# Applying the edge weights in the three weighted propagation layers: the Vector engine's one-hot tiles, the tensor engine's chunk sums and their waits

A Trainium2 kernel in raw Bass, reviewed for correctness before it was run.

## The reference

~~~python
import numpy as np
import jax
import jax.numpy as jnp
def _softmax(x, axis=-1):
    return jax.nn.softmax(x, axis=axis)
def _gelu(x):
    return jax.nn.gelu(x, approximate=True)
def _silu(x):
    return jax.nn.silu(x)
def _sigmoid(x):
    return jax.nn.sigmoid(x)
def _layernorm(x, axis=-1, eps=1e-05):
    m = jnp.mean(x, axis=axis, keepdims=True)
    v = jnp.var(x, axis=axis, keepdims=True)
    return (x - m) / jnp.sqrt(v + eps)
def _scatter_add(tgt, idx, src, axis=0):
    return tgt.at[idx].add(src)
def _segment_sum(src, seg, n):
    return jax.ops.segment_sum(src, seg, n)
kernel_name = 'mk_gnn_resnorm_d2_gnn_r32_095706'
def setup_inputs(seed: int=0):
    np.random.seed(seed)
    _w = jnp.asarray
    def _rec_inputs():
        import jax
        import jax.numpy as jnp
        _gk = jax.random.key(seed)
        x = -2.644e-07 + 0.002 * jax.random.normal(jax.random.fold_in(_gk, 1), (15625, 64), jnp.float32)
        src = jax.random.randint(jax.random.fold_in(_gk, 2), (250000,), 0, 15625, jnp.int32)
        dst = jnp.minimum((15625 * jax.random.uniform(jax.random.fold_in(_gk, 3), (250000,)) ** 2.0).astype(jnp.int32), 499999)
        _o = jnp.argsort(dst, stable=True)
        src = src[_o]
        dst = dst[_o]
        edge_weight = jax.random.uniform(jax.random.fold_in(_gk, 13), (250000,), jnp.float32, 0.0, 0.999999)
        return (x, src, dst, edge_weight)
    x, src, dst, edge_weight = _rec_inputs()
    def _L0_gnn_setup():
        import jax, jax.numpy as jnp
        import numpy as np
        N_USERS = 9375
        N_ITEMS = 6250
        N = N_USERS + N_ITEMS
        E = 1250000
        DIM = 64
        N_LAYERS = 3
        key = jax.random.key(seed)
        k1, k2, k3 = jax.random.split(key, 3)
        bound = float(np.sqrt(6.0 / (N + DIM)))
        embedding = jax.random.uniform(k1, (N, DIM), dtype=jnp.float32, minval=-bound, maxval=bound)
        edge_index = jax.random.randint(k2, (2, E), 0, N, dtype=jnp.int64)
        edge_weight = jax.random.uniform(k3, (E,), dtype=jnp.float32)
        return {'embedding': embedding, 'edge_index': edge_index, 'edge_weight': edge_weight}
    _L0_gnn_all = _L0_gnn_setup()
    _L0_gnn_in = {k: v for k, v in _L0_gnn_all.items() if k in ()}
    del _L0_gnn_all
    def _L1_gnn_setup():
        import jax, jax.numpy as jnp
        import numpy as np
        N_NODES = 50000
        N_EDGES = 25000
        IN_FEATS = 64
        H_FEATS = 64
        def _sage_conv(h, src, dst, W_self, W_neigh, b, n_nodes):
            agg = jax.ops.segment_sum(h[src], dst, num_segments=n_nodes)
            deg = jax.ops.segment_sum(jnp.ones_like(dst, dtype=h.dtype), dst, num_segments=n_nodes)
            agg = agg / jnp.maximum(deg, 1.0)[:, None]
            return h @ W_self + agg @ W_neigh + b
        key = jax.random.key(seed)
        ks = jax.random.split(key, 8)
        x = jax.random.normal(ks[0], (N_NODES, IN_FEATS), dtype=jnp.float32)
        src = jax.random.randint(ks[1], (N_EDGES,), 0, N_NODES, dtype=jnp.int64)
        dst = jax.random.randint(ks[2], (N_EDGES,), 0, N_NODES, dtype=jnp.int64)
        s1 = 1.0 / np.sqrt(IN_FEATS)
        s2 = 1.0 / np.sqrt(H_FEATS)
        W_self1 = jax.random.normal(ks[3], (IN_FEATS, H_FEATS), dtype=jnp.float32) * s1
        W_neigh1 = jax.random.normal(ks[4], (IN_FEATS, H_FEATS), dtype=jnp.float32) * s1
        b1 = jnp.zeros((H_FEATS,), dtype=jnp.float32)
        W_self2 = jax.random.normal(ks[5], (H_FEATS, H_FEATS), dtype=jnp.float32) * s2
        W_neigh2 = jax.random.normal(ks[6], (H_FEATS, H_FEATS), dtype=jnp.float32) * s2
        b2 = jnp.zeros((H_FEATS,), dtype=jnp.float32)
        return {'x': x, 'src': src, 'dst': dst, 'W_self1': W_self1, 'W_neigh1': W_neigh1, 'b1': b1, 'W_self2': W_self2, 'W_neigh2': W_neigh2, 'b2': b2}
    _L1_gnn_all = _L1_gnn_setup()
    _L1_gnn_in = {k: v for k, v in _L1_gnn_all.items() if k in ('W_self1', 'W_neigh1', 'b1', 'W_self2', 'W_neigh2', 'b2')}
    del _L1_gnn_all
    return {'x': x, 'src': src, 'dst': dst, 'edge_weight': edge_weight, 'L1_gnn_W_self1': _L1_gnn_in['W_self1'], 'L1_gnn_W_neigh1': _L1_gnn_in['W_neigh1'], 'L1_gnn_b1': _L1_gnn_in['b1'], 'L1_gnn_W_self2': _L1_gnn_in['W_self2'], 'L1_gnn_W_neigh2': _L1_gnn_in['W_neigh2'], 'L1_gnn_b2': _L1_gnn_in['b2']}
def reference(x, src, dst, edge_weight, L1_gnn_W_self1, L1_gnn_W_neigh1, L1_gnn_b1, L1_gnn_W_self2, L1_gnn_W_neigh2, L1_gnn_b2):
    import jax
    import jax.numpy as jnp
    def _L0_gnn_ref(embedding, edge_index, edge_weight):
        import jax, jax.numpy as jnp
        import numpy as np
        N_USERS = 9375
        N_ITEMS = 6250
        N = N_USERS + N_ITEMS
        E = 1250000
        DIM = 64
        N_LAYERS = 3
        row, col = (edge_index[0], edge_index[1])
        x = embedding
        acc = embedding
        for _ in range(N_LAYERS):
            msgs = edge_weight[:, None] * x[row]
            x = jax.ops.segment_sum(msgs, col, num_segments=N)
            acc = acc + x
        return acc / jnp.float32(N_LAYERS + 1)
    def _L1_gnn_ref(x, src, dst, W_self1, W_neigh1, b1, W_self2, W_neigh2, b2):
        import jax, jax.numpy as jnp
        import numpy as np
        N_NODES = 50000
        N_EDGES = 25000
        IN_FEATS = 64
        H_FEATS = 64
        def _sage_conv(h, src, dst, W_self, W_neigh, b, n_nodes):
            agg = jax.ops.segment_sum(h[src], dst, num_segments=n_nodes)
            deg = jax.ops.segment_sum(jnp.ones_like(dst, dtype=h.dtype), dst, num_segments=n_nodes)
            agg = agg / jnp.maximum(deg, 1.0)[:, None]
            return h @ W_self + agg @ W_neigh + b
        n = x.shape[0]
        h = _sage_conv(x, src, dst, W_self1, W_neigh1, b1, n)
        h = jax.nn.relu(h)
        h = _sage_conv(h, src, dst, W_self2, W_neigh2, b2, n)
        return h
    edge_index = jnp.stack([src, dst])
    x = _layernorm(x + _L0_gnn_ref(x, edge_index, edge_weight), axis=-1)
    x = _layernorm(x + _L1_gnn_ref(x, src, dst, L1_gnn_W_self1, L1_gnn_W_neigh1, L1_gnn_b1, L1_gnn_W_self2, L1_gnn_W_neigh2, L1_gnn_b2), axis=-1)
    return x
_drawn_inputs = setup_inputs
def setup_inputs(seed=0):
    import zlib
    import numpy as np
    out = dict(_drawn_inputs(seed))
    spreads = {'L1_gnn_b1': (0.0, 0.1), 'L1_gnn_b2': (0.0, 0.1)}
    factors = {}
    for name, (base, spread) in spreads.items():
        noise = np.random.default_rng([zlib.crc32(name.encode()), seed]).standard_normal(out[name].shape)
        drawn = base * np.exp(spread * noise) if base else spread * noise
        out[name] = jnp.asarray(drawn.astype(out[name].dtype))
    for name, factor in factors.items():
        out[name] = (out[name] * factor).astype(out[name].dtype)
    return out
~~~

## The kernel before

This version passed the check below.

Parts that the change does not touch are left out, as marked.

~~~python
from contextlib import ExitStack
import numpy as np
import concourse.bass as bass
from concourse import mybir
F32 = mybir.dt.float32
I32 = mybir.dt.int32
U16 = mybir.dt.uint16
BF16 = mybir.dt.bfloat16
ALU = mybir.AluOpType
ACT = mybir.ActivationFunctionType
AX = mybir.AxisListType
P = 128
N, D, E = 15625, 64, 250000
LIGHT, SAGE = 3, 2
LAYERS = LIGHT + SAGE
EPS = 1e-5
DB = 4
G = -(-N // (P * DB)) * DB
NB = G
WHOLE = N // P
NPAD = G * P
ROWS = -(-E // P)
FULL = E // P
LAST = E - FULL * P
CH = 16
EXTRAS, HEAD = 128, 128
ITEMS = ROWS + EXTRAS
CHUNKS = ITEMS // CH
TAIL = ITEMS - CHUNKS * CH
RSETS = -(-ROWS // P)
SETS = -(-ITEMS // P)
SLOTS = SETS * P
RING = 128
RCH = RING // CH
IDX = 4
GROUP, BANKS = 4, 4
AHEAD = GROUP * BANKS
GROUPS = CHUNKS * (CH // GROUP) + 1
BITS = 7
COUNT_P, COUNT_F = 125, E // 125
STARTS = EXTRAS + 1
EXTRAS_AT = 6
NOWHERE = 1 << 20
STEPS = G // DB
Q = 4
PART = [0, 48, 88, 112, G]
assert HEAD == P and EXTRAS == P and NB <= EXTRAS and HEAD % CH == 0 and SETS == RSETS + 1 and RSETS % 4 == 0
assert CHUNKS % 2 == 0 and 0 < TAIL <= GROUP and EXTRAS_AT < RCH and AHEAD == CH and RING % GROUP == 0
assert G <= 1 << BITS and GROUP * BITS < 31 and SLOTS % GROUP == 0 and RCH % 2 == 0
assert STEPS % 2 == 1 and CHUNKS >= 4 * STEPS
XNODES = 3
TOTAL = 2
def used(q):
    return sum(CH if c < CHUNKS else TAIL for c in range(q, CHUNKS + 1, RCH)) * 16
def build_program(nc, x, src, dst, edge_weight, w_self1, w_neigh1, b1, w_self2, w_neigh2, b2, out):
    table = [x] + [nc.dram_tensor(f"table{l}", (NPAD, D), F32, kind="Internal").ap() for l in range(1, LAYERS)]
    table_p = [None] + [t.rearrange("(p g) d -> p g d", p=P) for t in table[1:]]
    edges = nc.dram_tensor("edges", (ROWS, 3 * P), I32, kind="Internal").ap()
    edges_a = edges.rearrange("r (a e) -> r a e", a=3)
    by_block = nc.dram_tensor("by_block", (3 * E, 1), I32, kind="Internal").ap()
    by_block_a = by_block.rearrange("(a e) o -> a (e o)", a=3)
    ctx = ExitStack()
    with ctx:
        def sb(name, shape, dt=F32):
            return ctx.enter_context(nc.sbuf_tensor(name, shape, dt))
        def ps(name, shape, dt=F32):
            return ctx.enter_context(nc.psum_tensor(name, shape, dt))
        def sem(name):
            return ctx.enter_context(nc.semaphore(name))
# ... lines 70 to 75 left out
        edge_c = sb("edge_c", [P, 2, CH, 2])
        msg = sb("msg", [P, RING, D + 1])
        hot = sb("hot", [P, AHEAD, P])
        ident = sb("ident", [P, P])
        ones = sb("ones", [P, P])
# ... lines 81 to 116 left out
        RS = RSETS * P
# ... lines 118 to 131 left out
        unsorted_i = sb("unsorted_i", [1, 1], I32)
        before = hot[:, 0, 0:P]
        reached = hot[:, 1, 0:NB + 1]
        inside = hot[:, 2, 0:NB]
        filled_to = hot[:, 3, 0:NB]
        rank = hot[:, 4, 0:NB]
        place = hot[:, 5, 0:1]
        dst_e = hot[:, 5, 1:2]
        lists_at = hot[:, 5, 4:7]
        edge_e = hot[:, 6, 0:3].bitcast(I32)
        place_i = hot[:, 7, 0:3].bitcast(I32)
        iota_p = ps("iota_p", [P, P])
        sums = [ps(f"sums{i}", [P, 512]) for i in range(BANKS)]
# ... lines 145 to 166 left out
        idx_ready = sem("idx_ready")
        landed = [sem(f"landed{q}") for q in range(RCH)]
        cols_in = sem("cols_in")
        hots_ready = sem("hots_ready")
# ... lines 171 to 187 left out
        def if_unsorted(eng):
            eng.wait_ge(order_known, 1)
            return eng.If(eng.value_load(unsorted_i[0:1, 0:1], min_val=0, max_val=E) > 0)
        def each_row(eng, body):
            with eng.Fori(0, FULL) as r:
# ... lines 193 to 195 left out
        def _(sp):
            sp.dma_start(dst_i, dst.rearrange("(p f) -> p f", p=COUNT_P)).then_inc(dst_in, 16)
            sp.dma_start(next_dst[0:COUNT_P - 1, :], dst.rearrange("(p f) -> p f", p=COUNT_P)[1:COUNT_P, 0:1],
                         allow_slow_non_contiguous=True).then_inc(next_in, 16)
            def load_rows(a, list_, signal):
                r1 = (RSETS - 1) * P
# ... lines 202 to 261 left out
        def _(pool):
# ... lines 263 to 291 left out
            def index_chunk(layer, c, q):
                nc.gpsimd.tensor_copy(index[:, q % IDX, :], (src_t[:, :] if layer else src_x)[:, bass.ds(c * CH, CH)]
                                      ).then_inc(idx_ready, 1)
            def gather_chunk(layer, c, q, first=False, n=CH):
                pool.wait_ge(idx_ready, c + (layer * (CHUNKS + 1) + 1))
                if n == CH and not (first and q < IDX - 1):
                    before = (q + 1 - IDX) % RCH
                    pool.wait_ge(landed[before], (c + 1 - IDX - before) * (16 * CH // RCH) + (layer * used(before) + 16 * CH))
                if n == CH:
                    index_chunk(layer, c + 1, q + 1)
                for j in range(n):
                    if j % GROUP == 0:
                        if not first:
                            pool.wait_ge(bank_done, c * (CH // GROUP) + (layer * GROUPS + j // GROUP + 1 - RING // GROUP))
                        pool.sem_inc(paced, 1)
                    pool.indirect_dma_start(msg[:, q * CH + j, 0:D], None, table[layer],
                                            bass.IndirectOffsetOnAxis(index[:, q % IDX, j:j + 1], axis=0)
                                            ).then_inc(landed[q], 16)
            for l in range(LAYERS):
                if l:
                    pool.wait_ge(layer_in, l * Q * 16)
                else:
                    pool.wait_ge(src_tab, 1)
                index_chunk(l, 0, 0)
                for q in range(RCH):
# ... lines 317 to 320 left out
                        pool.indirect_dma_start(extra, None, edges, bass.IndirectOffsetOnAxis(extra_row[:, :], axis=0)).then_inc(extra_in, 16)
                    if l == 0 and q == RCH - 1:
                        pool.wait_ge(src_tab, 2 * RSETS // 4 + 2)
                    gather_chunk(l, q, q, first=True)
                with pool.Fori(1, CHUNKS // RCH) as turn:
                    for q in range(RCH):
                        gather_chunk(l, turn * RCH + q, q)
                for c in range(CHUNKS // RCH * RCH, CHUNKS):
                    gather_chunk(l, c, c % RCH)
                gather_chunk(l, CHUNKS, CHUNKS % RCH, n=TAIL)
                if l >= LIGHT:
                    half = l - LIGHT
                    if half == 0:
                        pool.wait_ge(degrees_known, 1)
                    pool.wait_ge(added, (l + 1) * ITEMS + AHEAD)
                    def means(n, h):
                        pool.wait_ge(mean_turned, n + (half * STEPS + 1))
                        gs = bass.ds(n * DB, DB)
                        pool.tensor_tensor(mean[:, h, :].rearrange("p (g d) -> p g d", g=DB), nodes[:, half, gs, :],
                                           rdeg[:, gs].unsqueeze(2).to_broadcast([P, DB, D]), ALU.mult).then_inc(mean_ready, 1)
                    steps(pool, means)
        @block.tensor
        def _(pe):
            pe.wait_ge(falls_set, 1)
            nc.tensor.matmul(stage[2][:, 0:2], ones[:, :], falls[:, :], start=True, stop=True).then_inc(falls_sum, 1)
            with if_unsorted(pe):
                pe.wait_ge(sort_count, 1)
                nc.tensor.matmul(stage[0][:, 0:NB + 1], ones[:, :], count[:, 0:NB + 1], start=True, stop=True).then_inc(ranked, 1)
                pe.wait_ge(before_set, 2)
                def rank_edges(r, n):
                    pe.wait_ge(inside_set, r + 1)
                    nc.tensor.matmul(stage[0][0:n, 0:NB], before[0:n, 0:n], inside[0:n, :], start=True, stop=True)
                    nc.tensor.matmul(stage[1][:, 0:NB], ones[0:n, :], inside[0:n, :], start=True, stop=True).then_inc(ranked, 1)
                each_row(pe, rank_edges)
            pe.wait_ge(ident_set, 2)
            for four in range(2 * RSETS // 4):
                if four % (RSETS // 4) == 0:
                    pe.wait_ge(src_done, 1 + four // (RSETS // 4))
                rows_f = src_f if four < RSETS // 4 else high.bitcast(F32)
                if four >= 2:
                    pe.wait_ge(src_tab, four - 1)
                for k in range(4):
                    c = (four % (RSETS // 4) * 4 + k) * P
                    tr = nc.tensor.transpose(stage[four % 2][:, k * P:(k + 1) * P], rows_f[:, c:c + P], ident[:, :])
                tr.then_inc(src_T, 1)
            for two in range(RSETS // 2):
                pe.wait_ge(rel_done, 1)
                if two >= BANKS:
                    pe.wait_ge(tab_done, two - BANKS + 1)
                for k in range(2):
                    nc.tensor.transpose(sums[two % BANKS][:, k * 2 * P:k * 2 * P + P], dst_rel[:, two * 2 + k, :], ident[:, :])
                    tr = nc.tensor.transpose(sums[two % BANKS][:, k * 2 * P + P:(k + 1) * 2 * P], rows[:, 2, two * 2 + k, :].bitcast(F32), ident[:, :])
                tr.then_inc(rel_T, 1)
            pe.wait_ge(regs_ready, 1)
            nc.tensor.transpose(stage[2][0:SETS, 0:P], regs_f[:, :], ident[:, :]).then_inc(regs_T, 1)
            pe.wait_ge(counted, 1)
            for k in range(2):
                nc.tensor.matmul(stage[0][0:EXTRAS, EXTRAS + k:EXTRAS + k + 1], count[:, k * EXTRAS:(k + 1) * EXTRAS], ones[:, 0:1], start=True, stop=True)
            nc.tensor.matmul(stage[0][0:1, 0:EXTRAS], ones[:, 0:1], count[:, EXTRAS:2 * EXTRAS], start=True, stop=True).then_inc(rows_known, 1)
            pe.wait_ge(extra_done, 1)
            for a in range(4):
                tr = nc.tensor.transpose(stage[1][:, a * EXTRAS:(a + 1) * EXTRAS],
                                         extra[:, 2 * P:3 * P].bitcast(F32) if a == 3 else extra_f[:, a, :], ident[0:EXTRAS, 0:EXTRAS])
            tr.then_inc(extra_T, 1)
            def sum_chunk(layer, width, c, q, n=CH, weighted=False):
                i = c * CH + layer * ITEMS
                if weighted:
                    pass
                elif n == CH:
                    pe.wait_ge(landed[q], (c - q) * (16 * CH // RCH) + (layer * used(q) + 16 * CH))
                else:
                    pe.wait_ge(landed[q], layer * used(q) + used(q))
                for j in range(n):
                    k = j // GROUP
                    if j % GROUP == 0:
                        pe.wait_ge(added, i + (j + GROUP))
                        pe.wait_ge(hots_ready, c * (CH // GROUP) + (layer * GROUPS + k + 1))
                    mm = nc.tensor.matmul(sums[k][:, j % GROUP * width:(j % GROUP + 1) * width], hot[:, j, :],
                                          msg[:, q * CH + j, 0:width], start=True, stop=True)
                    if j % GROUP == GROUP - 1 or j == n - 1:
                        mm.then_inc(bank_done, 1)
            def sum_layer(layer, width):
                with pe.Fori(0, CHUNKS // RCH) as turn:
                    for q in range(RCH):
                        sum_chunk(layer, width, turn * RCH + q, q, weighted=True)
                for c in range(CHUNKS // RCH * RCH, CHUNKS):
                    sum_chunk(layer, width, c, c % RCH, weighted=True)
                sum_chunk(layer, width, CHUNKS, CHUNKS % RCH, n=TAIL, weighted=True)
            def turn_self(l, n):
                pe.wait_ge(own_ready, n + (l * STEPS + 1))
                for two in range(DB // 2):
                    tr = nc.tensor.transpose(stage[0][:, two * P:(two + 1) * P], own[:, two * P:(two + 1) * P], ident[:, :])
                tr.then_inc(self_turned, 1)
            def product_self(l, n):
                pe.wait_ge(self_copied, n + (l * STEPS + 1))
                pe.wait_ge(self_out, n + (l * STEPS + 1))
                nc.tensor.matmul(stage[2][:, 0:DB * D], ones[0:1, :], bias[:, l, :, :].rearrange("p g d -> p (g d)"),
                                 start=True, stop=False)
                if l == 1:
                    nc.tensor.matmul(stage[2][:, 0:DB * D], ident[:, :],
                                     nodes[:, TOTAL, bass.ds(n * DB, DB), :].rearrange("p g d -> p (g d)"),
                                     start=False, stop=False)
                for two in range(DB // 2):
                    mm = nc.tensor.matmul(stage[2][:, two * P:(two + 1) * P], turned[:, 0, two * P:(two + 1) * P],
                                          weights[:, l, 0, :], start=False, stop=two == DB // 2 - 1)
                mm.then_inc(self_done, 1)
            def sage_layer(l, width):
                layer = LIGHT + l
                def step(n, q):
                    for k in range(4):
                        sum_chunk(layer, width, n * 4 + k, q + k)
                    product_self(l, n)
                turn_self(l, 0)
                with pe.Fori(0, STEPS // 2) as two:
                    step(two * 2, 0)
                    turn_self(l, two * 2 + 1)
                    step(two * 2 + 1, 4)
                    turn_self(l, two * 2 + 2)
                step(STEPS - 1, (STEPS - 1) % 2 * 4)
                for c in range(4 * STEPS, CHUNKS):
                    sum_chunk(layer, width, c, c % RCH)
                sum_chunk(layer, width, CHUNKS, CHUNKS % RCH, n=TAIL)
            def dense(l):
                def turn_over(n, h):
                    t = n + l * STEPS
                    pe.wait_ge(mean_ready, t + 1)
                    pe.wait_ge(mean_copied, t + 1)
                    for two in range(DB // 2):
                        tr = nc.tensor.transpose(stage[h][:, two * P:(two + 1) * P], mean[:, h, two * P:(two + 1) * P], ident[:, :])
                    tr.then_inc(mean_turned, 1)
                def product(n, h):
                    t = n + l * STEPS
                    pe.wait_ge(mean_copied, t + 3)
                    pe.wait_ge(dense_out, t + 1)
                    for two in range(DB // 2):
                        mm = nc.tensor.matmul(sums[h][:, two * P:(two + 1) * P], turned[:, h, two * P:(two + 1) * P],
                                              weights[:, l, 1, :], start=True, stop=True)
                    mm.then_inc(dense_done, 1)
                turn_over(0, 0)
                with pe.Fori(0, STEPS // 2) as two:
                    turn_over(two * 2 + 1, 1)
                    product(two * 2, 0)
                    turn_over(two * 2 + 2, 0)
                    product(two * 2 + 1, 1)
                product(STEPS - 1, 0)
            with pe.Fori(0, LIGHT) as l:
                sum_layer(l, D)
            pe.wait_ge(par_in, 16 * 2 * (4 + DB))
            pe.wait_ge(normed, Q)
            sage_layer(0, D + 1)
            dense(0)
            pe.wait_ge(hidden_ready, STEPS)
# ... lines 473 to 475 left out
        def _(act):
            def node_row(n):
                return nodes[:, n, :, :].rearrange("p g d -> p (g d)")
            def clear(n):
                nc.scalar.activation(node_row(n), zero[:, 0:1].to_broadcast([P, G * D]), ACT.Copy).then_inc(cleared, 1)
            def src_columns(n):
                to = (src_x if n < RSETS // 4 else src_t[:, :])
                act.wait_ge(src_T, n + 1)
                if n % (RSETS // 4) == 0:
                    nc.scalar.activation(to[:, 0:P], stage[n % 2][:, 0:P], ACT.Copy)
                    nc.scalar.activation(to[:, 2 * P:5 * P], stage[n % 2][:, P:4 * P], ACT.Copy).then_inc(src_tab, 1)
                else:
                    c = n % (RSETS // 4) * 512 + P
                    nc.scalar.activation(to[:, c:c + 512], stage[n % 2][:, :], ACT.Copy).then_inc(src_tab, 1)
            for n in range(2 * RSETS // 4):
                src_columns(n)
            for two in range(RSETS // 2):
                act.wait_ge(rel_T, two + 1)
                to = edge_t[:, :, :].rearrange("p (k c) a -> p k a c", c=P)
                nc.scalar.activation(to[:, two * 2 + 1:two * 2 + 3] if two else to[:, 0:3:2],
                                     sums[two % BANKS][:, :].rearrange("p (k a c) -> p k a c", k=2, a=2), ACT.Copy).then_inc(tab_done, 1)
            act.wait_ge(regs_T, 1)
# ... lines 498 to 519 left out
            def take_own(l, n):
                if not isinstance(n, int) or n:
                    act.wait_ge(self_turned, n + l * STEPS)
                nc.scalar.activation(own[:, :].rearrange("p (g d) -> p g d", g=DB),
                                     nodes[:, XNODES if l else TOTAL, bass.ds(n * DB, DB), :], ACT.Copy).then_inc(own_ready, 1)
            def copy_self(l, n):
                act.wait_ge(self_turned, n + (l * STEPS + 1))
# ... lines 527 to 563 left out
            for l in range(LAYERS):
# ... lines 565 to 570 left out
                if l == 0:
                    act.wait_ge(bounds_known, 1)
                    act.wait_ge(idx_ready, CHUNKS + 1)
                    clear(1)
                if l in (1, 2):
# ... lines 576 to 578 left out
                if l < LIGHT - 1:
                    for q in range(Q):
                        if q < Q - 1:
                            upto = act.value_load(done_by_i[0:1, PART[q + 1] - 1:PART[q + 1]], min_val=0, max_val=ITEMS)
                            act.wait_ge(added, upto + (l * ITEMS + AHEAD))
                        else:
                            act.wait_ge(added, (l + 1) * ITEMS + AHEAD)
                        act.dma_start(table_p[l + 1][:, PART[q]:PART[q + 1], :],
# ... lines 587 to 595 left out
        def _(dve):
# ... lines 597 to 604 left out
            nc.vector.memset(degree[:, :], 0.0)
            nc.vector.memset(msg[:, :, D:D + 1], 1.0)
            link(nc.vector.memset(count[:, :], 0.0))
            link(nc.vector.memset(count[0:COUNT_P, NB:NB + 1], float(COUNT_F)))
# ... lines 609 to 625 left out
            with if_unsorted(dve):
                sorted_ = [0]
                def step(ins, base=None):
                    sorted_[0] += 1
                    ins.then_inc(sort_chain, 1)
                    dve.wait_ge(sort_chain, sorted_[0] if base is None else base + sorted_[0])
                with dve.Fori(1, NB) as b:
                    nc.vector.tensor_scalar(below, dst_f, starts[0:COUNT_P, bass.ds(b, 1)], None, ALU.is_lt, ALU.add,
# ... lines 634 to 643 left out
                def place_edges(r, n):
# ... lines 645 to 652 left out
                    step(nc.vector.tensor_tensor(rank[0:n, :], filled_to[0:n, :], stage[0][0:n, 0:NB], ALU.add), base)
                    step(nc.vector.tensor_tensor(rank[0:n, :], rank[0:n, :], inside[0:n, :], ALU.mult), base)
                    step(nc.vector.tensor_reduce(place[0:n, :], rank[0:n, :], AX.X, ALU.add), base)
                    step(nc.vector.tensor_tensor(filled_to, filled_to, stage[1][:, 0:NB], ALU.add), base)
                    step(nc.vector.tensor_scalar(rank[0:n, 0:3], lists_at[0:n, :], place[0:n, :], None, ALU.add), base)
                    dve.wait_ge(row_sorted, r + 1)
                    step(nc.vector.tensor_copy(place_i[0:n, :], rank[0:n, 0:3]), base)
                    dve.sem_inc(placed, 1)
                    assert sorted_[0] == per_row
                each_row(dve, place_edges)
                dve.wait_ge(resorted, 16 * 15)
            dve.wait_ge(rows_in, 16 * 9)
            nc.vector.tensor_copy(src_f, src_rows).then_inc(src_done, 1)
            nc.vector.tensor_scalar(low, src_rows, P - 1, None, ALU.bitwise_and).then_inc(src_split, 1)
            nc.vector.tensor_scalar(high, src_rows, 7, None, ALU.arith_shift_right).then_inc(src_split, 1)
            dve.wait_ge(src_split, 2)
            nc.vector.scalar_tensor_tensor(high.bitcast(F32), low, float(G), high, ALU.mult, ALU.add).then_inc(src_done, 1)
            link(nc.vector.tensor_scalar(block_of[:, :], rows[:, 1, :, 0], 7, None, ALU.arith_shift_right))
            link(nc.vector.tensor_scalar(first_dst[:, :], block_of[:, :], float(P), None, ALU.mult))
            nc.vector.tensor_tensor(dst_rel, rows[:, 1, :, :], first_dst[:, :].unsqueeze(2).to_broadcast([P, RSETS, P]),
                                    ALU.subtract).then_inc(rel_done, 1)
            dve.wait_ge(item_set, 2)
            nc.vector.tensor_scalar(regs_f[:, 0:1], block_of[:, 0:1], float(NB - 1), None, ALU.min)
            nc.vector.tensor_scalar(regs_f[:, 2:SETS], block_of[:, 1:RSETS], float(NB - 1), None, ALU.min)
            nc.vector.tensor_scalar(regs_f[:, 1:2], lane_i[:, :], float(NB - 1), None, ALU.min).then_inc(regs_ready, 1)
            link(nc.vector.tensor_scalar(lane_first[:, :], lane_i[:, :], float(P), None, ALU.mult))
            for k, e in enumerate((P - 1, 0)):
                link(nc.vector.tensor_tensor(before_start[k], starts[:, 1:STARTS].unsqueeze(2).to_broadcast([P, EXTRAS, RSETS]),
                                             rows[:, 1, :, e].unsqueeze(1).to_broadcast([P, EXTRAS, RSETS]), ALU.is_gt))
                link(nc.vector.tensor_reduce(count[:, k * EXTRAS:(k + 1) * EXTRAS], before_start[k], AX.X, ALU.add))
            dve.sem_inc(counted, 1)
            dve.wait_ge(iota_set, 1)
            nc.vector.tensor_copy(iota_p[:, :], iota_i)
            dve.wait_ge(regs_copied, 1)
            link(nc.vector.tensor_copy(regs_four, regs_i[:, 0::GROUP]))
            for k in range(1, GROUP):
                link(nc.vector.scalar_tensor_tensor(regs_four, regs_i[:, k::GROUP], k * BITS, regs_four,
                                                    ALU.logical_shift_left, ALU.bitwise_or))
            dve.sem_inc(regs_packed, 1)
            dve.wait_ge(rows_known, 1)
            link(nc.vector.tensor_copy(extra_row[:, :], stage[0][0:EXTRAS, EXTRAS:EXTRAS + 1]))
            dve.sem_inc(extra_known, 1)
            link(nc.vector.tensor_copy(extra_rows[:, :], stage[0][0:EXTRAS, EXTRAS:EXTRAS + 2]))
            link(nc.vector.tensor_tensor(extra_first[:, :], extra_rows[:, 0:1], extra_rows[:, 1:2], ALU.is_equal))
            link(nc.vector.tensor_scalar(extra_first[:, :], extra_first[:, :], -float(NOWHERE), None, ALU.mult))
            link(nc.vector.tensor_tensor(extra_first[:, :], extra_first[:, :], lane_first[:, :], ALU.add))
            link(nc.vector.tensor_scalar(done_by[:, :], stage[0][0:1, 0:EXTRAS], float(EXTRAS), float(HEAD + EXTRAS), ALU.add, ALU.max))
            nc.vector.tensor_copy(done_by_i[:, :], done_by[:, :]).then_inc(bounds_known, 1)
            dve.wait_ge(extra_in, 16)
            low_x, high_x = extra_f[:, 3, :].bitcast(I32), extra_f[:, 4, :].bitcast(I32)
            nc.vector.tensor_copy(extra_f[:, 0, :], extra[:, 0:P])
            nc.vector.tensor_scalar(low_x, extra[:, 0:P], P - 1, None, ALU.bitwise_and)
            link(nc.vector.tensor_scalar(high_x, extra[:, 0:P], 7, None, ALU.arith_shift_right))
            nc.vector.scalar_tensor_tensor(extra_f[:, 1, :], low_x, float(G), high_x, ALU.mult, ALU.add)
            link(nc.vector.tensor_scalar(extra_f[:, 2, :], extra[:, P:2 * P], extra_first[:, :], None, ALU.subtract))
            dve.sem_inc(extra_done, 1)
            dve.wait_ge(tab_done, RSETS // 2 + 1)
            dve.wait_ge(regs_in, 16)
            dve.wait_ge(total_set, 1)
            def columns(layer, chunk, h):
                nc.vector.tensor_copy(edge_c[:, h, :, :], edge_t[:, bass.ds(chunk * CH, CH), :]).then_inc(cols_in, 1)
                dve.wait_ge(cols_in, chunk + (layer * (CHUNKS + 1) + 1))
            def one_hots(q, k, n):
                dst_rel = edge_c[:, q % 2, k * GROUP:k * GROUP + n, 0]
                return nc.vector.tensor_tensor(hot[:, k * GROUP:k * GROUP + n, :], iota_p[:, :].unsqueeze(1).to_broadcast([P, n, P]),
                                               dst_rel.unsqueeze(2).to_broadcast([P, n, P]), ALU.is_equal)
            def weigh(layer, c, q, k, n):
                if k == 0:
                    dve.wait_ge(landed[q], (c - q) * (16 * CH // RCH) + (layer * used(q) + 16 * CH) if n == GROUP else
                                layer * used(q) + used(q))
                m = msg[:, q * CH + k * GROUP:q * CH + k * GROUP + n, 0:D]
                w = edge_c[:, q % 2, k * GROUP:k * GROUP + n, 1]
                return nc.vector.tensor_tensor(m, m, w.unsqueeze(2).to_broadcast([P, n, D]), ALU.mult)
            def add_layer(layer, to, weighted, degrees=False):
                width = D + 1 if degrees else D
                flat = nodes[:, :, :, :].rearrange("p l g d -> p (l g) d")
                def load(c, k):
                    return nc.values_load_multi_w_load_instructions(
                        item_regs[0:1, bass.ds(c * (CH // GROUP) + k, 1)], engines=[mybir.EngineType.DVE],
                        min_val=0, max_val=(1 << GROUP * BITS) - 1,
                        skip_runtime_bounds_check_because="four blocks, seven bits each, by construction")[1][0]
                def add(c, j, four):
                    group = (four >> j % GROUP * BITS) & ((1 << BITS) - 1)
                    dve.wait_ge(added, c * CH + (layer * ITEMS + AHEAD + j))
                    got = sums[j // GROUP][:, j % GROUP * width:(j % GROUP + 1) * width]
                    if degrees:
                        d = degree[:, bass.ds(group, 1)]
                        nc.vector.tensor_tensor(d, d, got[:, D:D + 1], ALU.add).then_inc(deg_added, 1)
                    s = flat[:, bass.ds(group + to * G, 1), :]
                    nc.vector.tensor_tensor(s, s, got[:, 0:D].unsqueeze(1), ALU.add).then_inc(added, 1)
                def chunk(c, q, n, upcoming):
                    for k in range(-(-n // GROUP)):
                        four = load(c, k)
                        if k == 0 and upcoming:
                            columns(layer, c + 1, (q + 1) % 2)
                        dve.wait_ge(bank_done, c * (CH // GROUP) + (layer * GROUPS + k + 1))
                        ahead = max(min(GROUP, upcoming - k * GROUP), 0)
                        for j in range(min(GROUP, n - k * GROUP)):
                            add(c, k * GROUP + j, four)
                            if ahead and j == 0:
                                made = one_hots(q + 1, k, ahead)
                            if ahead and j == 1 and weighted:
                                made = weigh(layer, c + 1, (q + 1) % RCH, k, ahead)
                            if ahead and j == weighted:
                                made.then_inc(hots_ready, 1)
                columns(layer, 0, 0)
                for k in range(CH // GROUP):
                    made = one_hots(0, k, GROUP)
                    if weighted:
                        made = weigh(layer, 0, 0, k, GROUP)
                    made.then_inc(hots_ready, 1)
                with dve.Fori(0, CHUNKS // RCH) as turn:
                    for q in range(RCH):
                        chunk(turn * RCH + q, q, CH, CH)
                for c in range(CHUNKS // RCH * RCH, CHUNKS):
                    chunk(c, c % RCH, CH, CH if c + 1 < CHUNKS else TAIL)
                chunk(CHUNKS, CHUNKS % RCH, TAIL, 0)
                dve.wait_ge(added, (layer + 1) * ITEMS + AHEAD)
            with dve.Fori(0, LIGHT - 1) as l:
                dve.wait_ge(cleared, l + 1)
                add_layer(l, l, True)
                nc.vector.tensor_tensor(nodes[:, TOTAL, :, :], nodes[:, TOTAL, :, :],
                                        nodes[:, bass.ds(l, 1), :, :].rearrange("p l g d -> p (l g) d"), ALU.add).then_inc(summed, 1)
                dve.wait_ge(summed, l + 1)
            add_layer(LIGHT - 1, TOTAL, True)
            def totals(l, first, last):
                def total(n, h):
                    dve.wait_ge(dense_done, n + (l * STEPS + 1))
                    gs = bass.ds(n * DB, DB)
                    nc.vector.tensor_tensor(nodes[:, TOTAL if l else XNODES, gs, :], nodes[:, XNODES, gs, :],
                                            sums[h][:, 0:DB * D].rearrange("p (g d) -> p g d", g=DB), ALU.add).then_inc(dense_out, 1)
                with dve.Fori(first // 2, last // 2) as two:
                    total(two * 2, 0)
                    total(two * 2 + 1, 1)
                if last % 2:
                    total(last - 1, 0)
            def norm(n):
                def wide(v, q):
                    return v.unsqueeze(2).to_broadcast([P, PART[q + 1] - PART[q], D])
                for q in range(Q):
                    gs = slice(PART[q], PART[q + 1])
                    if n == 1:
                        totals(1, PART[q] // DB, PART[q + 1] // DB)
                        dve.wait_ge(dense_out, 2 + STEPS + PART[q + 1] // DB)
                    link(nc.vector.tensor_reduce(sum_f[:, gs], nodes[:, TOTAL, gs, :], AX.X, ALU.add))
                    link(nc.vector.tensor_scalar(stage[2][:, gs], sum_f[:, gs], 1.0 / D, None, ALU.mult))
                    nc.vector.tensor_tensor(nodes[:, TOTAL, gs, :], nodes[:, TOTAL, gs, :], wide(stage[2][:, gs], q),
                                            ALU.subtract).then_inc(centred, 1)
                for q in range(Q):
                    gs = slice(PART[q], PART[q + 1])
                    dve.wait_ge(squared, n * Q + q + 1)
                    link(nc.vector.tensor_reduce(sum_f[:, gs], nodes[:, XNODES if n == 0 else 0, gs, :], AX.X, ALU.add))
                    nc.vector.tensor_scalar(rstd[:, gs], sum_f[:, gs], 1.0 / (D * (LIGHT + 1) ** 2) if n == 0 else 1.0 / D, EPS,
                                            ALU.mult, ALU.add).then_inc(var_set, 1)
                for q in range(Q):
                    gs = slice(PART[q], PART[q + 1])
                    dve.wait_ge(std_set, n * Q + q + 1)
                    link(nc.vector.reciprocal(stage[2][:, gs], rstd[:, gs]))
                    nc.vector.tensor_tensor(nodes[:, TOTAL, gs, :], nodes[:, TOTAL, gs, :], wide(stage[2][:, gs], q),
                                            ALU.mult).then_inc(normed, 1)
            norm(0)
            dve.wait_ge(cleared, 3)
            add_layer(LIGHT, 0, False, degrees=True)
            dve.wait_ge(deg_added, ITEMS)
            link(nc.vector.tensor_scalar(rdeg[:, :], degree[:, 0:G], 1.0, None, ALU.max))
            nc.vector.reciprocal(rdeg[:, :], rdeg[:, :]).then_inc(degrees_known, 1)
            dve.wait_ge(self_out, 1 + STEPS)
            totals(0, 0, STEPS)
            dve.wait_ge(cleared, 4)
            add_layer(LIGHT + 1, 1, False)
            dve.wait_ge(self_out, 1 + 2 * STEPS)
            norm(1)
ARGS = ["x", "src", "dst", "edge_weight", "L1_gnn_W_self1", "L1_gnn_W_neigh1", "L1_gnn_b1",
        "L1_gnn_W_self2", "L1_gnn_W_neigh2", "L1_gnn_b2"]
def kernel(**inputs):
    import concourse.bacc as bacc
    from concourse.bass_utils import run_bass_kernel_spmd
    nc = bacc.Bacc("TRN2", target_bir_lowering=False, num_devices=1)
    arrays, args = {}, []
    for name in ARGS:
        a = np.ascontiguousarray(inputs[name])
        arrays[f"in_{name}"] = a
        args.append(nc.dram_tensor(f"in_{name}", a.shape, mybir.dt.from_np(a.dtype), kind="ExternalInput").ap())
    args.append(nc.dram_tensor("out", (N, D), F32, kind="ExternalOutput").ap())
    build_program(nc, *args)
    result = run_bass_kernel_spmd(nc, [arrays], core_ids=[0])
    return result.results[0]["out"]
~~~

## The change

In the three weighted layers the edge weight moves from the gathered rows in `msg` to the selection matrices in `hot`. `weigh` multiplies each group of one-hots by its weights, so each matmul sums weighted rows directly. The Vector engine then no longer waits for gathers to land; the tensor engine takes that wait in `sum_chunk`, as it already did in the unweighted layers. Selection matrices can thus be prepared ahead of the gathers, and one `sum_chunk` serves all five layers.

~~~diff
--- before.py
+++ after.py
@@ -381,13 +381,11 @@
             for a in range(4):
                 tr = nc.tensor.transpose(stage[1][:, a * EXTRAS:(a + 1) * EXTRAS],
                                          extra[:, 2 * P:3 * P].bitcast(F32) if a == 3 else extra_f[:, a, :], ident[0:EXTRAS, 0:EXTRAS])
             tr.then_inc(extra_T, 1)
-            def sum_chunk(layer, width, c, q, n=CH, weighted=False):
+            def sum_chunk(layer, width, c, q, n=CH):
                 i = c * CH + layer * ITEMS
-                if weighted:
-                    pass
-                elif n == CH:
+                if n == CH:
                     pe.wait_ge(landed[q], (c - q) * (16 * CH // RCH) + (layer * used(q) + 16 * CH))
                 else:
                     pe.wait_ge(landed[q], layer * used(q) + used(q))
                 for j in range(n):
@@ -401,12 +399,12 @@
                         mm.then_inc(bank_done, 1)
             def sum_layer(layer, width):
                 with pe.Fori(0, CHUNKS // RCH) as turn:
                     for q in range(RCH):
-                        sum_chunk(layer, width, turn * RCH + q, q, weighted=True)
+                        sum_chunk(layer, width, turn * RCH + q, q)
                 for c in range(CHUNKS // RCH * RCH, CHUNKS):
-                    sum_chunk(layer, width, c, c % RCH, weighted=True)
-                sum_chunk(layer, width, CHUNKS, CHUNKS % RCH, n=TAIL, weighted=True)
+                    sum_chunk(layer, width, c, c % RCH)
+                sum_chunk(layer, width, CHUNKS, CHUNKS % RCH, n=TAIL)
             def turn_self(l, n):
                 pe.wait_ge(own_ready, n + (l * STEPS + 1))
                 for two in range(DB // 2):
                     tr = nc.tensor.transpose(stage[0][:, two * P:(two + 1) * P], own[:, two * P:(two + 1) * P], ident[:, :])
@@ -715,15 +713,12 @@
             def one_hots(q, k, n):
                 dst_rel = edge_c[:, q % 2, k * GROUP:k * GROUP + n, 0]
                 return nc.vector.tensor_tensor(hot[:, k * GROUP:k * GROUP + n, :], iota_p[:, :].unsqueeze(1).to_broadcast([P, n, P]),
                                                dst_rel.unsqueeze(2).to_broadcast([P, n, P]), ALU.is_equal)
-            def weigh(layer, c, q, k, n):
-                if k == 0:
-                    dve.wait_ge(landed[q], (c - q) * (16 * CH // RCH) + (layer * used(q) + 16 * CH) if n == GROUP else
-                                layer * used(q) + used(q))
-                m = msg[:, q * CH + k * GROUP:q * CH + k * GROUP + n, 0:D]
+            def weigh(q, k, n):
+                h = hot[:, k * GROUP:k * GROUP + n, :]
                 w = edge_c[:, q % 2, k * GROUP:k * GROUP + n, 1]
-                return nc.vector.tensor_tensor(m, m, w.unsqueeze(2).to_broadcast([P, n, D]), ALU.mult)
+                return nc.vector.tensor_tensor(h, h, w.unsqueeze(2).to_broadcast([P, n, P]), ALU.mult)
             def add_layer(layer, to, weighted, degrees=False):
                 width = D + 1 if degrees else D
                 flat = nodes[:, :, :, :].rearrange("p l g d -> p (l g) d")
                 def load(c, k):
@@ -751,16 +746,16 @@
                             add(c, k * GROUP + j, four)
                             if ahead and j == 0:
                                 made = one_hots(q + 1, k, ahead)
                             if ahead and j == 1 and weighted:
-                                made = weigh(layer, c + 1, (q + 1) % RCH, k, ahead)
+                                made = weigh(q + 1, k, ahead)
                             if ahead and j == weighted:
                                 made.then_inc(hots_ready, 1)
                 columns(layer, 0, 0)
                 for k in range(CH // GROUP):
                     made = one_hots(0, k, GROUP)
                     if weighted:
-                        made = weigh(layer, 0, 0, k, GROUP)
+                        made = weigh(0, k, GROUP)
                     made.then_inc(hots_ready, 1)
                 with dve.Fori(0, CHUNKS // RCH) as turn:
                     for q in range(RCH):
                         chunk(turn * RCH + q, q, CH, CH)
~~~

## The check

The check is the build for the chip, then a run in the instruction-level simulator with its race detector on. The run must end, and the outputs must be finite and agree with the reference within bounds. The ways it can end:

A. it passes
B. a data race: two accesses to the same memory (SBUF, PSUM or DRAM) that nothing orders, a PSUM bank conflict among them
C. a semaphore race: a wait that different increments can meet, or an increment or clear that is not ordered with a wait and can change what the wait sees
D. deadlock or hang: instructions wait on each other for ever, whether the build finds the cycle, the simulator stops, or the run times out
E. NaN or inf turns up in an output or on the way
F. wrong values: finite, but they differ from the reference by more than the check allows
G. a read of memory that was never written or still holds another tile's data, or an access out of bounds
H. the build refuses the kernel: no space, an operand or instruction that the hardware rules do not allow, or a check of the builder such as low-precision accumulation
I. the chip stops the program with an error

## The review, before the run

**`hot`, Vector engine against itself (least trust).** `one_hots` writes `hot[:, k*GROUP:k*GROUP+n, :]`, and the new `weigh` reads and rewrites exactly those bytes: `tensor_tensor(h, h, w..., ALU.mult)`. The old `weigh` touched `msg`, so the pair had no dependency. It now has a read-after-write and a write-after-write on one engine.

- **Prologue of `add_layer`.** `made = one_hots(0, k, GROUP)` is followed at once by `made = weigh(0, k, GROUP)`. The first `made` gets no `then_inc`, and there is no wait between the two. This happens four times per weighted layer, starting with layer 0.
- **`chunk`.** `one_hots` is issued after `add(c, 0)`, and `weigh` after `add(c, 1)`. The only wait between them is in `add`: `dve.wait_ge(added, c * CH + (layer * ITEMS + AHEAD + j))` with j = 1. The first add alone satisfies it, and that add was issued before `one_hots`. The wait that would cover `one_hots` is the j = 2 one, met by the second add, and it comes after `weigh`.

The Trainium skill's page "VectorE: DVE Perf Modes" says the drain between Vector instructions does not make a same-engine read-after-write safe, and that a semaphore is the remedy. It also reports that one intervening instruction removed the effect on silicon. That could excuse the chunk body on the chip but not the prologue, and an intervening instruction is not a semaphore order.

The kernel treats this hazard as real elsewhere. `columns` waits on its own `cols_in` before the copy is read, and `add` waits on its own `added`. `dve.wait_ge(src_split, 2)`, `dve.wait_ge(dense_out, ...)` and the many `link(...)` calls do the same. Unlinked writes such as `low_x` are still followed by a linked instruction before they are read. The new pair has no such cover, so a race detector should report it.

**`hot`, Vector engine against tensor engine.** Safe. `hots_ready` is raised by the last writer, `weigh`. A group is rewritten only after `wait_ge(bank_done, c*4 + layer*GROUPS + k + 1)`.

**`msg`.** Pool's gathers write it and only the tensor engine reads columns 0:D now. The restored wait asks `landed[q]` for turn·256 + layer·used(q) + 256, which is 16 gathers of 16 each. Slot reuse is held by Pool's `bank_done` wait, eight chunks back. The unweighted layers already ran this protocol.

**`landed` counts.** ITEMS = 2082, CHUNKS = 130 and TAIL = 2. The tail uses slot 2 and waits for `layer*used(2) + used(2)`, the exact total. A gather of the slot's next turn is issued only after the tensor engine has passed its wait, so later increments cannot satisfy it early.

**`hots_ready` counts.** Four in the prologue, 129·4 for chunks 1 to 129 and one for the tail give 521 = GROUPS. The tail has `ahead` = 2, which is not zero, and j = 1 exists in chunk 129, so its increment fires.

**`edge_c` parity.** `weigh(q + 1, ...)` and `one_hots(q + 1, ...)` both take `(q + 1) % 2`, the half that `columns(layer, c + 1, (q + 1) % 2)` filled and waited for.

**Deadlock.** The Vector engine loses a wait. The tensor engine gains one on gathers, which depend on older matmuls, older gathers and index copies, and on setup work or the previous layer's table stores. No cycle appears.

**Shapes and hardware rules.** `h` is [P, n, 128] fp32 and the weight broadcasts to [P, n, 128]. Both inputs are SBUF tensors starting at partition 0. The matmul widths do not change.

**Numerics and stale reads.** A sum of (one-hot·w)·row equals a sum of one-hot·(w·row) up to fp32 rounding. Padded lanes needed a finite `w` before too. No new bytes are read uninitialised.

Chances: A 9%, B 84%, C 1%, D 1%, E 1%, F 2%, G 1%, H 1%, I 0%.

Forecast: B.

## The result

The version failed with a data race.

~~~text
RaceCondition: Single-core race (core 0)
READ(hot) without proper synchronization with prior op WRITE(hot) which is DVE instruction #49, but this READ is only synchronized with DVE instructions through #48.
Prior Instruction I-9258 : DVE TensorTensor wait:S[cols_in]>=R[DVE_tmp_9255] out=[dt.float32@hot_set:[[2048, 128], [1, 512]]] in=[dt.float32@iota_p_set:[[128, 128], [0, 4], [1, 128]], dt.float32@edge_c_set:[[64, 128], [2, 4], [0, 128]]] op=AluOpType.is_equal 
Current Instruction I-9259 : DVE TensorTensor out=[dt.float32@hot_set:[[2048, 128], [1, 512]]] in=[dt.float32@hot_set:[[2048, 128], [1, 512]], dt.float32@edge_c_set+1:[[64, 128], [2, 4], [0, 128]]] op=AluOpType.mult  update:S[hots_ready]++1
~~~

## The repair

A later version passed the same check. Against the failing version:

~~~diff
--- before.py
+++ after.py
@@ -161,19 +161,19 @@
         rel_done, rel_T, tab_done = sem("rel_done"), sem("rel_T"), sem("tab_done")
         extra_known, extra_in, extra_done, extra_T = (sem(n) for n in ("extra_known", "extra_in", "extra_done", "extra_T"))
         bounds_known = sem("bounds_known")
         total_set = sem("total_set")
         cleared = sem("cleared")
         layer_in = sem("layer_in")
         idx_ready = sem("idx_ready")
         landed = [sem(f"landed{q}") for q in range(RCH)]
         cols_in = sem("cols_in")
-        hots_ready = sem("hots_ready")
+        hots_made, hots_ready = sem("hots_made"), sem("hots_ready")
         bank_done = sem("bank_done")
         added = sem("added")
         deg_added, summed = sem("deg_added"), sem("summed")
         paced = sem("paced")
         centred, squared, var_set, std_set, normed = (sem(n) for n in ("centred", "squared", "var_set", "std_set", "normed"))
         own_ready, self_turned, self_copied, self_done, self_out = (
             sem(n) for n in ("own_ready", "self_turned", "self_copied", "self_done", "self_out"))
         degrees_known, weights_clear = sem("degrees_known"), sem("weights_clear")
         mean_ready, mean_turned, mean_copied = sem("mean_ready"), sem("mean_turned"), sem("mean_copied")
@@ -708,19 +708,20 @@
             dve.wait_ge(regs_in, 16)
             dve.wait_ge(total_set, 1)
             def columns(layer, chunk, h):
                 nc.vector.tensor_copy(edge_c[:, h, :, :], edge_t[:, bass.ds(chunk * CH, CH), :]).then_inc(cols_in, 1)
                 dve.wait_ge(cols_in, chunk + (layer * (CHUNKS + 1) + 1))
             def one_hots(q, k, n):
                 dst_rel = edge_c[:, q % 2, k * GROUP:k * GROUP + n, 0]
                 return nc.vector.tensor_tensor(hot[:, k * GROUP:k * GROUP + n, :], iota_p[:, :].unsqueeze(1).to_broadcast([P, n, P]),
                                                dst_rel.unsqueeze(2).to_broadcast([P, n, P]), ALU.is_equal)
-            def weigh(q, k, n):
+            def weigh(layer, c, q, k, n):
+                dve.wait_ge(hots_made, c * (CH // GROUP) + (layer * GROUPS + k + 1))
                 h = hot[:, k * GROUP:k * GROUP + n, :]
                 w = edge_c[:, q % 2, k * GROUP:k * GROUP + n, 1]
                 return nc.vector.tensor_tensor(h, h, w.unsqueeze(2).to_broadcast([P, n, P]), ALU.mult)
             def add_layer(layer, to, weighted, degrees=False):
                 width = D + 1 if degrees else D
                 flat = nodes[:, :, :, :].rearrange("p l g d -> p (l g) d")
                 def load(c, k):
                     return nc.values_load_multi_w_load_instructions(
                         item_regs[0:1, bass.ds(c * (CH // GROUP) + k, 1)], engines=[mybir.EngineType.DVE],
@@ -740,27 +741,30 @@
                         four = load(c, k)
                         if k == 0 and upcoming:
                             columns(layer, c + 1, (q + 1) % 2)
                         dve.wait_ge(bank_done, c * (CH // GROUP) + (layer * GROUPS + k + 1))
                         ahead = max(min(GROUP, upcoming - k * GROUP), 0)
                         for j in range(min(GROUP, n - k * GROUP)):
                             add(c, k * GROUP + j, four)
                             if ahead and j == 0:
                                 made = one_hots(q + 1, k, ahead)
+                                if weighted:
+                                    made.then_inc(hots_made, 1)
                             if ahead and j == 1 and weighted:
-                                made = weigh(q + 1, k, ahead)
+                                made = weigh(layer, c + 1, q + 1, k, ahead)
                             if ahead and j == weighted:
                                 made.then_inc(hots_ready, 1)
                 columns(layer, 0, 0)
                 for k in range(CH // GROUP):
                     made = one_hots(0, k, GROUP)
                     if weighted:
-                        made = weigh(0, k, GROUP)
+                        made.then_inc(hots_made, 1)
+                        made = weigh(layer, 0, 0, k, GROUP)
                     made.then_inc(hots_ready, 1)
                 with dve.Fori(0, CHUNKS // RCH) as turn:
                     for q in range(RCH):
                         chunk(turn * RCH + q, q, CH, CH)
                 for c in range(CHUNKS // RCH * RCH, CHUNKS):
                     chunk(c, c % RCH, CH, CH if c + 1 < CHUNKS else TAIL)
                 chunk(CHUNKS, CHUNKS % RCH, TAIL, 0)
                 dve.wait_ge(added, (layer + 1) * ITEMS + AHEAD)
             with dve.Fori(0, LIGHT - 1) as l:
~~~

## Which parts matter

Each of these was run through the same check:

- only the part of the repair at lines 170 to 170 (from `hots_ready = sem("hots_ready")`) of the failing version: failed with a data race, as before

## Why

**The fault.** The change made two consecutive Vector instructions share a buffer they had not shared before. `one_hots` writes `hot[:, k * GROUP:k * GROUP + n, :]`. The new `weigh` takes `h = hot[:, k * GROUP:k * GROUP + n, :]` as both input and output. In the version before, `weigh` worked on `msg`, so the pair could be issued back to back with one increment on the last of them.

**The place reported.** The prior instruction writes `[[2048, 128], [1, 512]]` of `hot` at offset 0, which is 4 slots of 128 values, so k = 0. It reads half 0 of `edge_c` and carries a wait on `cols_in`. The current instruction has the next number and carries `update:S[hots_ready]++1`. That is the prologue of `add_layer`:

- `columns(layer, 0, 0)` copies into `edge_c` and waits on `cols_in`.
- `made = one_hots(0, k, GROUP)` writes `hot` and increments nothing.
- `made = weigh(0, k, GROUP)` reads `hot` with no wait in front of it.

The wait value sits in a register. With chunk 0 this fits the copy built inside `dve.Fori(0, LIGHT - 1)`, because the call for `LIGHT - 1` has a constant layer. In the prologue the trip changes the value of the `cols_in` wait but not the buffers used, so the first trip already has the hazard.

**The numbers in the message.** The read is "only synchronized with DVE instructions through #48", and the write is #49. The last Vector data instruction before `one_hots` is the copy in `columns`. Its `cols_in` wait covers it, which fits #48, though this mapping is inferred. Program order on one engine does not count as synchronization here.

**The second site.** In `chunk`, `weigh` follows `add(c, 1)`. That add's wait has j = 1 and is met by the add with j = 0, which was issued before `one_hots`. By the code this site is unordered too. The run stopped at the prologue, so a report there is not run.

**The repair.** Four pieces form one cure:

- `hots_made` is declared.
- Each weighted `one_hots`, in the prologue and in `chunk`, gets `made.then_inc(hots_made, 1)`.
- `weigh` waits with `dve.wait_ge(hots_made, c * (CH // GROUP) + (layer * GROUPS + k + 1))`.
- `weigh` takes `layer` and `c` again, and both call sites pass them.

Increments per weighted layer are 4 in the prologue, 129·4 for chunks 1 to 129, and 1 for the tail. That is 521 = `GROUPS`. The weighted layers are 0, 1 and 2, so `layer * GROUPS` is the exact count at the start of each. Every wait therefore names the increment of the `one_hots` just issued. That increment comes earlier on the same engine, so no cycle arises.

This is a cure and not a silencing, because `weigh` now starts after `one_hots` has completed. It orders the read-after-write and the write-after-write alike.

**What the runs decide.** The declaration line alone failed as before, as it must, since it orders nothing. The pieces cannot sensibly be split further: the wait is inside `weigh`, so both sites must increment, and a wait without increments would hang (not run). No line of the repair is unrelated to the fault.

The repair leaves the restored `landed[q]` wait in `sum_chunk` and the weighting of `hot` untouched. The repaired version passed, so those parts of the change meet the check.

## On a chip

The skill page "VectorE: DVE Perf Modes" says that the drain between Vector instructions does not make a same-engine read-after-write safe without a semaphore, and reports stale reads for a [P,1] scalar and for the tail of a tile just written. Here the reader runs over the same 512 values from the start, a pattern not among those measured, so stale one-hots in the prologue are possible but not shown. In `chunk` an add stands between the pair, and one intervening instruction removed the effect in those measurements.

## The review in hindsight

The review forecast B and named both sites, the prologue first, with "there is no wait between the two". The deciding step was asking what the old `weigh` touched: moving it from `msg` to `hot` created a dependency between two instructions that had none. The second was checking which earlier instruction the `added` wait with j = 1 covers, instead of taking any wait in between as cover. Comparing with `columns`, `src_split` and `link(...)`, whose definition is not printed, showed that the kernel takes care to order such pairs in those places.

The remark that an intervening instruction "could excuse the chunk body on the chip but not the prologue" holds as written, since no instruction stands between the pair in the prologue. It should not be taken to mean that the measured stale reads included the prologue's pattern. The measured cases were a [P,1] scalar operand and a read of a tile's tail, not a full re-read in the same order. The forecast did not rest on it.

## What to carry to other kernels

When an operation is moved from one buffer to another, list again what each neighbouring instruction on the same engine reads and writes: a pair that needed no ordering may now be producer and consumer. Program order on the Vector engine did not satisfy the race detector for this read-after-write, and the skill's Vector page says that a same-engine read-after-write is not made safe on silicon by the drain either. A wait that stands between the two helps only if the increment that meets it cannot come before the producer has completed; in `chunk` it came from an add issued before the producer. Put the increment on the producer and the wait before the consumer, and count both across every site and layer.
